# A change to a kernel

A Trainium2 kernel in raw Bass. Each change is traced through the code before it is run; then its result is given, and at the end why.

## The inputs

From the reference program:

~~~python
kernel_name = 'mk_seq_preln_d1_jaxref_r8_2db59b'
_drawn_inputs = setup_inputs
def setup_inputs(seed: int=0):
    np.random.seed(seed)
    _w = jnp.asarray
    def _L0_attn_setup():
        import jax, jax.numpy as jnp
        import numpy as np
        EMBED_DIM = 128
        key = jax.random.key(seed)
        ks = jax.random.split(key, 9)
        B, S, D = (4, 512, EMBED_DIM)
        s = 1.0 / np.sqrt(D)
        inp = {'x': jax.random.normal(ks[0], (B, S, D), dtype=jnp.float32)}
        names = ['q', 'k', 'v', 'out']
        for i, n in enumerate(names):
            inp[f'w_{n}'] = jax.random.uniform(ks[1 + 2 * i], (D, D), jnp.float32, -s, s)
            inp[f'b_{n}'] = jax.random.uniform(ks[2 + 2 * i], (D,), jnp.float32, -s, s)
        return inp
    _L0_attn_in = _L0_attn_setup()
    def _L0_ffn_setup():
        import jax, jax.numpy as jnp
        import numpy as np
        B, S, H, I, E = (2, 512, 128, 64, 8)
        key = jax.random.key(seed)
        ks = jax.random.split(key, 5)
        scale_h = 1.0 / np.sqrt(H)
        scale_i = 1.0 / np.sqrt(I)
        return {'hidden_states': jax.random.normal(ks[0], (B, S, H), dtype=jnp.float32), 'gate_w': jax.random.normal(ks[1], (E, H), dtype=jnp.float32) * scale_h, 'w_gate': jax.random.normal(ks[2], (E, I, H), dtype=jnp.float32) * scale_h, 'w_up': jax.random.normal(ks[3], (E, I, H), dtype=jnp.float32) * scale_h, 'w_down': jax.random.normal(ks[4], (E, H, I), dtype=jnp.float32) * scale_i}
    _L0_ffn_in = _L0_ffn_setup()
    _d = {'L0_attn_x': _L0_attn_in['x'], 'L0_attn_w_q': _L0_attn_in['w_q'], 'L0_attn_b_q': _L0_attn_in['b_q'], 'L0_attn_w_k': _L0_attn_in['w_k'], 'L0_attn_b_k': _L0_attn_in['b_k'], 'L0_attn_w_v': _L0_attn_in['w_v'], 'L0_attn_b_v': _L0_attn_in['b_v'], 'L0_attn_w_out': _L0_attn_in['w_out'], 'L0_attn_b_out': _L0_attn_in['b_out'], 'L0_ffn_gate_w': _L0_ffn_in['gate_w'], 'L0_ffn_w_gate': _L0_ffn_in['w_gate'], 'L0_ffn_w_up': _L0_ffn_in['w_up'], 'L0_ffn_w_down': _L0_ffn_in['w_down']}
    _x0 = _d['L0_attn_x']
    _d['L0_attn_x'] = jax.random.normal(jax.random.fold_in(jax.random.key(seed), 1), (8, 256, 128), dtype=_x0.dtype)
    del _x0
    return _d
def setup_inputs(seed=0):
    import zlib
    import numpy as np
    out = dict(_drawn_inputs(seed))
    spreads = {}
    factors = {'L0_attn_b_q': 4.869, 'L0_attn_b_k': 8.0}
    for name, (base, spread) in spreads.items():
        noise = np.random.default_rng([zlib.crc32(name.encode()), seed]).standard_normal(out[name].shape)
        drawn = base * np.exp(spread * noise) if base else spread * noise
        out[name] = jnp.asarray(drawn.astype(out[name].dtype))
    for name, factor in factors.items():
        out[name] = (out[name] * factor).astype(out[name].dtype)
    return out
~~~

## The kernel

This version passes the check below. Parts that the changes do not touch are left out, as marked.

~~~python
from contextlib import ExitStack
import concourse.bass as bass
from concourse import mybir
F32 = mybir.dt.float32
F32R = mybir.dt.float32r
BF16 = mybir.dt.bfloat16
ALU = mybir.AluOpType
ACT = mybir.ActivationFunctionType
AX_X = mybir.AxisListType.X
P = 128
D = 128
BATCHES, SEQ = 8, 256
EXPERTS, HIDDEN = 8, 64
BT = SEQ // P
TILES = BATCHES * BT
CHUNKS = EXPERTS * HIDDEN // P
PER_CHUNK = P // HIDDEN
SCALE = float(D) ** -0.5
EPS = 1e-5
PENALTY = -1e30
LOOPED = 3
AHEAD = 2 * BT
PAIRS = (BATCHES - LOOPED) // 2
WQ, WK, WV, WOT, BQ, BK, BV = 0, D, 2 * D, 3 * D, 4 * D, 4 * D + 1, 4 * D + 2
ATTN_COLS = 4 * D + 3
def layer_kernel(nc, x, attn_w, bo, gate_up_t, down_t, router_t, out):
    with ExitStack() as ctx:
        def sb(name, shape, dt=F32):
            return ctx.enter_context(nc.sbuf_tensor(name, shape, dt))
        def bank(name):
            return ctx.enter_context(nc.psum_tensor(name, [P, 512], F32))
        def sem(name):
            return ctx.enter_context(nc.semaphore(name))
        x_all = sb("x_all", [P, TILES, D])
        x_bias = sb("x_bias", [P, TILES, D])
        x_mid = sb("x_mid", [P, TILES, D])
        y_all = sb("y_all", [P, TILES, D])
        attn_sb = sb("attn_sb", [P, ATTN_COLS])
        bo_row = sb("bo_row", [1, D])
# ... lines 40 to 42 left out
        down_w = sb("down_w", [P, CHUNKS, D])
        router_w = sb("router_w", [P, EXPERTS])
        ident = sb("ident", [P, P])
        ones = sb("ones", [P, P])
        bv_wide = sb("bv_wide", [P, P])
        bq_wide = sb("bq_wide", [P, P])
# ... lines 49 to 56 left out
        out_bias = sb("out_bias", [P, D])
        qk_bias = sb("qk_bias", [P, 1])
# ... lines 59 to 93 left out
        hid_t = sb("hid_t", [P, 2, CHUNKS, SEQ])
        tanh_g = sb("tanh_g", [P, 2, SEQ])
        silu2 = sb("silu2", [P, 2, SEQ])
        turn_bank = bank("turn_bank")
# ... lines 98 to 100 left out
        attn_bank = bank("attn_bank")
        even_bank, odd_bank = bank("gate_up_even"), bank("gate_up_odd")
        down_bank = bank("down_bank")
        loop_banks = (even_bank, odd_bank, attn_bank, even_bank)
        wide_banks = (even_bank, odd_bank, score_bank, probs_bank)
        x_first_in, x_rest_in = sem("x_first_in"), sem("x_rest_in")
        attn_in, bo_in, gate_up_in, down_in, router_in = (
            sem("attn_in"), sem("bo_in"), sem("gate_up_in"), sem("down_in"), sem("router_in"))
        out_stored = sem("out_stored")
        filled, wide_set = sem("filled"), sem("wide_set")
        ident_set, penalty_set, prefer_set = sem("ident_set"), sem("penalty_set"), sem("prefer_set")
        m_multiplied, vo_w_multiplied, bias_multiplied = (
            sem("m_multiplied"), sem("vo_w_multiplied"), sem("bias_multiplied"))
        m_ready, vo_w_ready, bias_ready = sem("m_ready"), sem("vo_w_ready"), sem("bias_ready")
        split_hi, split_ready = sem("split_hi"), sem("split_ready")
        stats1_done, mv1_done, var1_done, rstd1_done, shift1_done = (
            sem("stats1_done"), sem("mv1_done"), sem("var1_done"), sem("rstd1_done"), sem("shift1_done"))
# ... lines 118 to 125 left out
        stats2_done, mv2_done, var2_done, rstd2_done, xm_done = (
            sem("stats2_done"), sem("mv2_done"), sem("var2_done"), sem("rstd2_done"), sem("xm_done"))
# ... lines 128 to 134 left out
        xs_done, xs_turned, xs_hi_ready, xs_lo_ready = (
            sem("xs_done"), sem("xs_turned"), sem("xs_hi_ready"), sem("xs_lo_ready"))
        gate_up_done, tanh_done, silu_done, hid_done = (
            sem("gate_up_done"), sem("tanh_done"), sem("silu_done"), sem("hid_done"))
        down_done, y_done = sem("down_done"), sem("y_done")
        x_dram = x.rearrange("b (h p) d -> p (b h) d", p=P)
        out_dram = out.rearrange("b (h p) d -> p (b h) d", p=P)
        def batch_tiles(buffer, b):
            return buffer[:, bass.ds(b * BT, BT), :]
        def tile_of(buffer, b, t):
            return buffer[:, bass.ds(b * BT + t, 1), :].rearrange("p a d -> p (a d)")
        def cols(t, width=P):
            return slice(t * width, (t + 1) * width)
        block = ctx.enter_context(nc.Block())
        @block.sync
        def _(sp):
            sp.dma_start(x_all[:, 0:AHEAD, :], x_dram[:, 0:AHEAD, :]).then_inc(x_first_in, 16)
            sp.dma_start(x_all[:, AHEAD:TILES, :], x_dram[:, AHEAD:TILES, :]).then_inc(x_rest_in, 16)
            sp.dma_start(down_w[:, :, :], down_t.rearrange("(c p) d -> p c d", p=P)).then_inc(down_in, 16)
            with sp.Fori(0, BATCHES) as h:
                sp.wait_ge(y_done, h + 1)
                sp.dma_start(batch_tiles(out_dram, h), batch_tiles(y_all, h)).then_inc(out_stored, 16)
            sp.wait_ge(out_stored, 16 * BATCHES)
        @block.gpsimd
        def _(pool):
            nc.gpsimd.memset(ident[:, :], 0.0).then_inc(ident_set, 1)
            pool.wait_ge(ident_set, 1)
            nc.gpsimd.affine_select(out=ident[:, :], in_=ident[:, :], compare_op=ALU.not_equal, fill=1.0,
                                    base=0, pattern=[[-1, P]], channel_multiplier=1).then_inc(ident_set, 1)
            def inverse_std1(lo, hi, step):
                pool.wait_ge(mv1_done, hi)
                nc.gpsimd.tensor_tensor(rstd1[:, lo:hi], mv1[:, lo:hi, 1], eps[:, lo:hi], ALU.add
                                        ).then_inc(var1_done, 1)
                pool.wait_ge(var1_done, step)
                nc.gpsimd.tensor_tensor(rstd1[:, lo:hi], rstd1[:, lo:hi], half_neg[:, lo:hi], ALU.pow
                                        ).then_inc(rstd1_done, 1)
            def inverse_std2(j, p):
                pool.wait_ge(mv2_done, j + 1)
                nc.gpsimd.tensor_tensor(var2[:, p, :], mv2[:, p, :, 1], eps[:, 0:BT], ALU.add
                                        ).then_inc(var2_done, 1)
                pool.wait_ge(var2_done, j + 1)
                nc.gpsimd.tensor_tensor(rstd2[:, p, :], var2[:, p, :], half_neg[:, 0:BT], ALU.pow
                                        ).then_inc(rstd2_done, 1)
            def normalise2(j, p):
                def spread(v):
                    return v.rearrange("p (t a) -> p t a", a=1).broadcast_to([P, BT, D])
                nc.gpsimd.tensor_tensor(centred[:, p, :, :], batch_tiles(x_mid, j), spread(mv2[:, p, :, 0]),
                                        ALU.subtract).then_inc(centred_done, 1)
                pool.wait_ge(centred_done, j + 1)
                nc.gpsimd.tensor_tensor(xm[:, p, :, :], centred[:, p, :, :], spread(rstd2[:, p, :]),
                                        ALU.mult).then_inc(xm_done, 1)
            def add_bias(i):
                bias = out_bias[:, :].rearrange("p (a d) -> p a d", a=1).broadcast_to([P, BT, D])
                nc.gpsimd.tensor_tensor(batch_tiles(x_bias, i), batch_tiles(x_all, i), bias, ALU.add
                                        ).then_inc(x_bias_ready, 1)
            pool.wait_ge(filled, 3)
            inverse_std1(0, AHEAD, 1)
            nc.gpsimd.memset(penalty[:, :, :, :], 0.0).then_inc(penalty_set, 1)
            pool.wait_ge(penalty_set, 1)
            nc.gpsimd.affine_select(out=penalty[:, :, :, :], in_=penalty[:, :, :, :], compare_op=ALU.not_equal,
                                    fill=PENALTY, base=0,
                                    pattern=[[-PER_CHUNK, CHUNKS], [-1, PER_CHUNK], [0, HIDDEN]],
                                    channel_multiplier=1).then_inc(penalty_set, 1)
            nc.gpsimd.iota(prefer[:, :, :], pattern=[[0, BT], [-1, EXPERTS]], base=EXPERTS,
                           channel_multiplier=0, allow_small_or_imprecise_dtypes=True).then_inc(prefer_set, 1)
            inverse_std1(AHEAD, LOOPED * BT, 2)
            inverse_std1(LOOPED * BT, TILES, 3)
            pool.wait_ge(x_rest_in, 16)
            pool.wait_ge(split_hi, 1)
            nc.gpsimd.tensor_tensor(gate_up_lo[:, :, :, :], gate_up[:, :, :, :],
                                    gate_up_hi[:, :, :, :].bitcast(F32), ALU.subtract).then_inc(split_ready, 1)
            pool.wait_ge(bias_ready, 1)
            for b in range(LOOPED):
                add_bias(b)
            for b in range(LOOPED):
# ... lines 210 to 220 left out
        def _(act):
            act.dma_start(attn_sb[:, :], attn_w).then_inc(attn_in, 16)
            act.dma_start(bo_row[:, :], bo).then_inc(bo_in, 16)
            act.dma_start(gate_up[:, :, :, :], gate_up_t.rearrange("d (a c p) -> d a c p", a=2, p=P)
                          ).then_inc(gate_up_in, 16)
            act.dma_start(router_w[:, :], router_t).then_inc(router_in, 16)
            nc.scalar.preload_act_table(ACT.Exp)
            def keep_vo_product():
                product = odd_bank
                act.wait_ge(vo_w_multiplied, 1)
                nc.scalar.activation(vo_sb[:, 0:D], product[:, 0:D], ACT.Copy)
                nc.scalar.activation(vo_sb[:, D:D + 1], product[:, D:D + 1], ACT.Copy, scale=SCALE
                                     ).then_inc(vo_w_ready, 1)
            def keep_biases():
                products = even_bank
                act.wait_ge(bias_multiplied, 1)
                nc.scalar.activation(qk_bias[:, :], products[:, D:D + 1], ACT.Copy, scale=SCALE)
                nc.scalar.activation(out_bias[:, :], products[:, 0:D], ACT.Copy).then_inc(bias_ready, 1)
            def normalise1(i, p):
                for t in range(BT):
                    tile = bass.ds(i * BT + t, 1)
                    last = nc.scalar.activation(xn[:, p, t, :], tile_of(x_all, i, t), ACT.Identity,
                                                scale=rstd1[:, tile], bias=shift1[:, tile])
                last.then_inc(xn_done, 1)
            def keep_xn(i, p, source=turn_bank):
                act.wait_ge(xn_turned, i + 1)
                nc.scalar.activation(xn_t[:, p, :], source[:, 0:SEQ], ACT.Copy).then_inc(xn_t_ready, 1)
            def keep_q(i, p, source=query_bank):
                act.wait_ge(q_multiplied, i + 1)
                nc.scalar.activation(q_t[:, p, :], source[:, 0:SEQ], ACT.Identity, scale=SCALE,
                                     bias=q_bias[:, 0:1]).then_inc(q_ready, 1)
            def keep_vo(i, p, source=probs_bank):
                act.wait_ge(vo_multiplied, i + 1)
                nc.scalar.activation(vo[:, p, :, :],
                                     source[:, 0:BT * (D + 1)].rearrange("p (t n) -> p t n", t=BT),
                                     ACT.Copy).then_inc(vo_ready, 1)
            def exponents(i, p, source=score_bank, tiles=range(BT)):
                act.wait_ge(bias_done, i + 1)
                for t in tiles:
                    last = nc.scalar.activation(probs[:, p, t, :], source[:, cols(t, SEQ)], ACT.Exp,
                                                bias=exp_bias[:, p, t:t + 1], accum_out=row_sum[:, p, t:t + 1])
                if t == BT - 1:
                    last.then_inc(exp_done, 1)
            def keep_probs(i, p, source=probs_bank):
                act.wait_ge(probs_turned, i + 1)
                nc.scalar.activation(probs_t[:, p, :, :], source[:, :].rearrange("p (j i) -> p j i", j=BT),
                                     ACT.Copy).then_inc(probs_t_ready, 1)
            def keep_xm(j, p):
                act.wait_ge(xm_turned, j + 1)
                nc.scalar.activation(xm_t[:, p, :], turn_bank[:, 0:SEQ], ACT.Copy).then_inc(xm_t_ready, 1)
            def exp_of_top(j, p):
                act.wait_ge(top_done, j + 1)
                nc.scalar.activation(exp_top[:, p, :], top[:, p, :], ACT.Exp, scale=-1.0).then_inc(top_exp_done, 1)
            def weigh_xm(j, p):
                act.wait_ge(route_w_done, j + 1)
                for t in range(BT):
                    last = nc.scalar.activation(xs[:, p, t, :], xm[:, p, t, :], ACT.Copy,
                                                scale=route_w[:, p, t:t + 1])
                last.then_inc(xs_done, 1)
            def keep_unrouted(j, p):
                act.wait_ge(unrouted_turned, j + 1)
                nc.scalar.activation(unrouted_t[:, p, :], query_bank[0:EXPERTS, 0:SEQ], ACT.Copy
                                     ).then_inc(unrouted_t_ready, 1)
            def round_xs(j, p):
                act.wait_ge(xs_turned, j + 1)
                nc.scalar.activation(xs_hi[:, p, :], turn_bank[:, 0:SEQ], ACT.Copy).then_inc(xs_hi_ready, 1)
            def tanh_of_gate(h, c, banks=loop_banks):
                act.wait_ge(gate_up_done, CHUNKS * h + c + 1)
                if c >= 2 or banks is wide_banks:
                    act.wait_ge(silu_done, CHUNKS * h + c - 1)
                nc.scalar.activation(tanh_g[:, c % 2, :], banks[c][:, 0:SEQ], ACT.Tanh, scale=0.5
                                     ).then_inc(tanh_done, 1)
            def round_weights():
                act.wait_ge(gate_up_in, 16)
                nc.scalar.activation(gate_up_hi[:, :, :, :], gate_up[:, :, :, :], ACT.Copy).then_inc(split_hi, 1)
            keep_vo_product()
            keep_xn(0, 0)
            keep_xn(1, 1, attn_bank)
            keep_q(0, 0)
            keep_vo(0, 0)
            round_weights()
            keep_biases()
            keep_q(1, 1, turn_bank)
            exponents(0, 0)
            keep_vo(1, 1, attn_bank)
            keep_xn(2, 0, even_bank)
            keep_probs(0, 0)
            keep_q(2, 0, odd_bank)
# ... lines 309 to 314 left out
            exp_of_top(0, 0)
            act.wait_ge(shift1_done, 1)
            act.wait_ge(xn_done, 3)
            normalise1(3, 1)
            weigh_xm(0, 0)
            keep_unrouted(0, 0)
            round_xs(0, 0)
            def one_pass(i, j, h, a, p):
                keep_xn(i, a, query_bank)
                keep_xm(j, a)
                tanh_of_gate(h, 0)
                keep_q(i, a)
                exp_of_top(j, a)
                keep_vo(i, a)
                tanh_of_gate(h, 1)
                exponents(i, a, tiles=[0])
                tanh_of_gate(h, 2)
                exponents(i, a, tiles=[1])
                tanh_of_gate(h, 3)
                weigh_xm(j, a)
                keep_probs(i, a)
                keep_unrouted(j, a)
                round_xs(j, a)
# ... lines 338 to 340 left out
                             1 - p, p)
                    normalise1(pair * 2 + (LOOPED + p + 1), p)
            one_pass(7, 5, 4, 1, 0)
            tanh_of_gate(5, 0, wide_banks)
            for j, h in ((6, 5), (7, 6)):
                keep_xm(j, j % 2)
                tanh_of_gate(h, 1, wide_banks)
                exp_of_top(j, j % 2)
                tanh_of_gate(h, 2, wide_banks)
                weigh_xm(j, j % 2)
                keep_unrouted(j, j % 2)
                tanh_of_gate(h, 3, wide_banks)
                round_xs(j, j % 2)
                tanh_of_gate(h + 1, 0, wide_banks)
            for c in range(1, CHUNKS):
                tanh_of_gate(7, c, wide_banks)
        @block.vector
        def _(dve):
            nc.vector.memset(eps[:, :], EPS).then_inc(filled, 1)
            nc.vector.memset(half_neg[:, :], -0.5).then_inc(filled, 1)
            nc.vector.memset(ones[:, :], 1.0).then_inc(filled, 1)
            def statistics1(lo, hi):
                for t in range(lo, hi):
                    nc.vector.bn_stats(stats1[:, t, :], x_all[:, t, :]).then_inc(stats1_done, 1)
                for t in range(lo, hi):
                    dve.wait_ge(stats1_done, t + 1)
                    nc.vector.bn_aggr(mv1[:, t, :], stats1[:, t, :]).then_inc(mv1_done, 1)
            def mean_shift(lo, hi):
                dve.wait_ge(rstd1_done, 3)
                nc.vector.scalar_tensor_tensor(out=shift1[:, lo:hi], in0=mv1[:, lo:hi, 0], scalar=-1.0,
                                               in1=rstd1[:, lo:hi], op0=ALU.mult, op1=ALU.mult
                                               ).then_inc(shift1_done, 1)
            def row_shift(i, p):
                dve.wait_ge(vo_ready, i + 1)
                nc.vector.tensor_scalar(shift[:, p, :], vo[:, p, :, D], qk_bias[:, 0:1], None, ALU.add
                                        ).then_inc(shift_done, 1)
            def row_maxima(i, p, source=score_bank):
                dve.wait_ge(scored, i + 1)
                nc.vector.tensor_reduce(neg_max[:, p, :], source[:, :].rearrange("p (t j) -> p t j", t=BT),
                                        AX_X, ALU.max, negate=True).then_inc(max_done, 1)
            def less_shift(i, p):
                dve.wait_ge(shift_done, i + 1)
                dve.wait_ge(max_done, i + 1)
                nc.vector.tensor_tensor(neg_max_less[:, p, :], neg_max[:, p, :], shift[:, p, :], ALU.subtract
                                        ).then_inc(less_done, 1)
            def exponent_bias(i, p):
                dve.wait_ge(less_done, i + 1)
                nc.vector.tensor_tensor(exp_bias[:, p, :], neg_max_less[:, p, :], shift[:, p, :], ALU.add
                                        ).then_inc(bias_done, 1)
            def row_inverse(i, p):
                dve.wait_ge(exp_done, i + 1)
                nc.vector.reciprocal(row_inv[:, p, :], row_sum[:, p, :]).then_inc(row_inv_done, 1)
            def add_attention(i, p, source=attn_bank):
                dve.wait_ge(x_bias_ready, i + 1)
                dve.wait_ge(row_inv_done, i + 1)
# ... lines 396 to 403 left out
            def statistics2(j, p):
                dve.wait_ge(x_mid_done, j + 1)
                carry_wait()
                for t in range(BT):
                    last = nc.vector.bn_stats(stats2[:, p, t, :], tile_of(x_mid, j, t))
                last.then_inc(stats2_done, 1)
            def moments2(j, p):
                dve.wait_ge(stats2_done, j + 1)
                carry_wait()
                for t in range(BT):
                    last = nc.vector.bn_aggr(mv2[:, p, t, :], stats2[:, p, t, :])
                last.then_inc(mv2_done, 1)
            def normalise1(i, p):
                for t in range(BT):
                    last = nc.vector.tensor_scalar(xn[:, p, t, :], x_all[:, i * BT + t, :],
                                                   mv1[:, i * BT + t, 0:1], rstd1[:, i * BT + t:i * BT + t + 1],
                                                   ALU.subtract, ALU.mult)
                last.then_inc(xn_done, 1)
            def choose_expert(j, p, source=query_bank):
                logits = source[:, 0:BT * EXPERTS].rearrange("p (t e) -> p t e", t=BT)
                def spread(v):
                    return v[:, p, :].rearrange("p (t a) -> p t a", a=1).broadcast_to([P, BT, EXPERTS])
                dve.wait_ge(logits_done, j + 1)
                nc.vector.tensor_reduce(top[:, p, :], logits, AX_X, ALU.max).then_inc(top_done, 1)
                dve.wait_ge(top_done, j + 1)
                nc.vector.tensor_tensor(is_top[:, p, :, :], logits, spread(top), ALU.is_equal
                                        ).then_inc(is_top_done, 1)
                dve.wait_ge(is_top_done, j + 1)
                nc.vector.tensor_tensor(ranked[:, p, :, :], is_top[:, p, :, :], prefer[:, :, :], ALU.mult
                                        ).then_inc(ranked_done, 1)
                dve.wait_ge(ranked_done, j + 1)
                nc.vector.tensor_reduce(first[:, p, :], ranked[:, p, :, :], AX_X, ALU.max).then_inc(first_done, 1)
                dve.wait_ge(first_done, j + 1)
                nc.vector.tensor_tensor(unrouted[:, p, :, :], ranked[:, p, :, :], spread(first), ALU.not_equal
                                        ).then_inc(unrouted_done, 1)
            def one_and_exp_of_top(j, p):
                dve.wait_ge(top_exp_done, j + 1)
                nc.vector.tensor_scalar(exp_top1[:, p, :], exp_top[:, p, :], 1.0, None, ALU.add
                                        ).then_inc(exp_top1_done, 1)
            def weight_of_expert(j, p):
                dve.wait_ge(exp_top1_done, j + 1)
                nc.vector.reciprocal(route_w[:, p, :], exp_top1[:, p, :]).then_inc(route_w_done, 1)
            def rest_of_xs(j, p):
                dve.wait_ge(xs_hi_ready, j + 1)
                nc.vector.tensor_tensor(xs_lo[:, p, :], turn_bank[:, 0:SEQ], xs_hi[:, p, :].bitcast(F32),
                                        ALU.subtract).then_inc(xs_lo_ready, 1)
            def hidden(h, p, c, banks=loop_banks):
                gate_up_bank = banks[c]
                dve.wait_ge(tanh_done, CHUNKS * h + c + 1)
                nc.vector.scalar_tensor_tensor(out=silu2[:, c % 2, :], in0=tanh_g[:, c % 2, :], scalar=1.0,
                                               in1=gate_up_bank[:, 0:SEQ], op0=ALU.add, op1=ALU.mult
                                               ).then_inc(silu_done, 1)
                dve.wait_ge(silu_done, CHUNKS * h + c + 1)
                nc.vector.scalar_tensor_tensor(out=hid_t[:, p, c, :], in0=gate_up_bank[:, SEQ:2 * SEQ], scalar=0.5,
                                               in1=silu2[:, c % 2, :], op0=ALU.mult, op1=ALU.mult
                                               ).then_inc(hid_done, 1)
            def add_experts(h):
                dve.wait_ge(down_done, h + 1)
                nc.vector.tensor_tensor(batch_tiles(y_all, h),
                                        down_bank[:, 0:BT * D].rearrange("p (t d) -> p t d", t=BT),
                                        batch_tiles(x_mid, h), ALU.add).then_inc(y_done, 1)
            def keep_m():
                dve.wait_ge(m_multiplied, 1)
                nc.vector.tensor_copy(m_sb[:, :], even_bank[:, 0:D]).then_inc(m_ready, 1)
                nc.vector.tensor_scalar(q_bias[:, :], even_bank[:, D:D + 1], SCALE, None, ALU.mult
                                        ).then_inc(m_ready, 1)
            dve.wait_ge(x_first_in, 16)
            statistics1(0, AHEAD)
            dve.wait_ge(attn_in, 16)
            nc.vector.tensor_copy(bv_wide[:, :], attn_sb[:, BV:BV + 1].broadcast_to([P, P])).then_inc(wide_set, 1)
            nc.vector.tensor_copy(bq_wide[:, :], attn_sb[:, BQ:BQ + 1].broadcast_to([P, P])).then_inc(wide_set, 1)
            keep_m()
            dve.wait_ge(rstd1_done, 1)
            normalise1(0, 0)
            normalise1(1, 1)
            dve.wait_ge(x_rest_in, 16)
            statistics1(AHEAD, LOOPED * BT)
            statistics1(LOOPED * BT, LOOPED * BT + 4)
            statistics1(LOOPED * BT + 4, TILES)
            row_maxima(0, 0)
            dve.wait_ge(bias_ready, 1)
            row_shift(0, 0)
            less_shift(0, 0)
            exponent_bias(0, 0)
            dve.wait_ge(rstd1_done, 2)
            normalise1(2, 0)
            row_maxima(1, 1, down_bank)
            row_shift(1, 1)
# ... lines 492 to 515 left out
            def one_pass(i, j, h, a, p):
                hidden(h, p, 0)
                choose_expert(j, a, attn_bank)
                row_maxima(i, a)
                row_shift(i, a)
                one_and_exp_of_top(j, a)
                less_shift(i, a)
                weight_of_expert(j, a)
                exponent_bias(i, a)
                hidden(h, p, 1)
                hidden(h, p, 2)
                hidden(h, p, 3)
                row_inverse(i, a)
                rest_of_xs(j, a)
# ... lines 530 to 537 left out
            one_pass(7, 5, 4, 1, 0)
            add_attention(7, 1)
            add_experts(4)
            hidden(5, 1, 0, wide_banks)
            statistics2(7, 1)
            moments2(7, 1)
            for j, h in ((6, 5), (7, 6)):
                choose_expert(j, j % 2)
                one_and_exp_of_top(j, j % 2)
                weight_of_expert(j, j % 2)
                hidden(h, h % 2, 1, wide_banks)
                hidden(h, h % 2, 2, wide_banks)
                rest_of_xs(j, j % 2)
                hidden(h, h % 2, 3, wide_banks)
                hidden(h + 1, 1 - h % 2, 0, wide_banks)
                add_experts(h)
            for c in range(1, CHUNKS):
                hidden(7, 1, c, wide_banks)
            add_experts(7)
        @block.tensor
        def _(pe):
            wq, wk, wv, wo_t = (attn_sb[:, w:w + D] for w in (WQ, WK, WV, WOT))
            def m_product():
                pe.wait_ge(attn_in, 16)
                nc.tensor.matmul(even_bank[:, 0:D], wq, wk, start=True, stop=True)
                nc.tensor.matmul(even_bank[:, D:D + 1], wk, attn_sb[:, BQ:BQ + 1], start=True, stop=True
                                 ).then_inc(m_multiplied, 1)
            def vo_product():
                nc.tensor.matmul(odd_bank[:, 0:D], wv, wo_t, start=True, stop=True)
                nc.tensor.matmul(odd_bank[:, D:D + 1], wq, attn_sb[:, BK:BK + 1], start=True, stop=True
                                 ).then_inc(vo_w_multiplied, 1)
            def bias_products():
                biases = even_bank
                pe.wait_ge(m_ready, 2)
                pe.wait_ge(wide_set, 2)
                nc.tensor.matmul(biases[:, D:D + 1], bq_wide[:, :], attn_sb[:, BK:BK + 1], start=True, stop=True)
                pe.wait_ge(filled, 3)
                pe.wait_ge(bo_in, 16)
                nc.tensor.matmul(biases[:, 0:D], bv_wide[:, :], wo_t, start=True, stop=False)
                nc.tensor.matmul(biases[:, 0:D], ones[0:1, :], bo_row[:, :], start=False, stop=True
                                 ).then_inc(bias_multiplied, 1)
            def turn(source, p, done, target=turn_bank):
                for t in range(BT):
                    last = nc.tensor.transpose(target[:, cols(t)], source[:, p, t, :], ident[:, :])
                last.then_inc(done, 1)
            def turn_xn(i, p, target=turn_bank):
                pe.wait_ge(xn_done, i + 1)
                turn(xn, p, xn_turned, target)
            def query(i, p, target=query_bank):
                pe.wait_ge(xn_t_ready, i + 1)
                nc.tensor.matmul(target[:, 0:SEQ], m_sb[:, :], xn_t[:, p, :], start=True, stop=True
                                 ).then_inc(q_multiplied, 1)
            def value(i, p, target=probs_bank):
                pe.wait_ge(xn_t_ready, i + 1)
                for t in range(BT):
                    last = nc.tensor.matmul(target[:, cols(t, D + 1)], xn_t[:, p, cols(t)], vo_sb[:, :],
                                            start=True, stop=True)
                last.then_inc(vo_multiplied, 1)
            def scores(i, p, target=score_bank):
                pe.wait_ge(q_ready, i + 1)
                for t in range(BT):
                    last = nc.tensor.matmul(target[:, cols(t, SEQ)], q_t[:, p, cols(t)], xn_t[:, p, :],
                                            start=True, stop=True)
                last.then_inc(scored, 1)
            def turn_probs(i, p, target=probs_bank):
                pe.wait_ge(vo_ready, i + 1)
                pe.wait_ge(exp_done, i + 1)
# ... lines 605 to 616 left out
            def turn_xm(j, p):
                pe.wait_ge(xm_done, j + 1)
                turn(xm, p, xm_turned)
            def logits(j, p, target=query_bank):
                pe.wait_ge(xm_t_ready, j + 1)
                for t in range(BT):
                    last = nc.tensor.matmul(target[:, cols(t, EXPERTS)], xm_t[:, p, cols(t)],
                                            router_w[:, :], start=True, stop=True)
                last.then_inc(logits_done, 1)
            def turn_unrouted(j, p):
                pe.wait_ge(unrouted_done, j + 1)
                for t in range(BT):
                    last = nc.tensor.transpose(query_bank[0:EXPERTS, cols(t)], unrouted[:, p, t, :], ident[:, :])
                last.then_inc(unrouted_turned, 1)
            def turn_xs(j, p):
                pe.wait_ge(xs_done, j + 1)
                turn(xs, p, xs_turned)
            def gate_and_up(h, p, c, banks=loop_banks):
                target = banks[c]
                if c == 0:
                    pe.wait_ge(xs_lo_ready, h + 1)
                    pe.wait_ge(unrouted_t_ready, h + 1)
                if banks is wide_banks:
                    pe.wait_ge(hid_done, max(CHUNKS * 5, CHUNKS * h + c + 1 - CHUNKS))
                elif banks[c] in banks[:c]:
                    pe.wait_ge(hid_done, CHUNKS * h + banks.index(banks[c]) + 1)
                for which in range(2):
                    half = target[:, cols(which, SEQ)]
                    w_hi, w_lo = gate_up_hi[:, which, c, :], gate_up_lo[:, which, c, :]
                    if which == 0:
                        nc.tensor.matmul(half, penalty[:, c, :, :].rearrange("e s i -> e (s i)"),
                                         unrouted_t[:, p, :], start=True, stop=False)
                    nc.tensor.matmul(half, w_lo, xs_hi[:, p, :], start=(which == 1), stop=False)
                    nc.tensor.matmul(half, w_hi, xs_lo[:, p, :], start=False, stop=False)
                    last = nc.tensor.matmul(half, w_hi, xs_hi[:, p, :], start=False, stop=True)
                last.then_inc(gate_up_done, 1)
            def down(h, p, t, chunks):
                pe.wait_ge(hid_done, CHUNKS * h + chunks[-1] + 1)
                for c in chunks:
                    last = nc.tensor.matmul(down_bank[:, cols(t)], hid_t[:, p, c, cols(t)], down_w[:, c, :],
                                            start=(c == 0), stop=(c == CHUNKS - 1))
                if t == BT - 1 and c == CHUNKS - 1:
                    last.then_inc(down_done, 1)
            every = list(range(CHUNKS))
            m_product()
            vo_product()
            pe.wait_ge(ident_set, 2)
            turn_xn(0, 0)
            turn_xn(1, 1, attn_bank)
            query(0, 0)
            pe.wait_ge(vo_w_ready, 1)
            value(0, 0)
            scores(0, 0)
            bias_products()
            query(1, 1, turn_bank)
            value(1, 1, attn_bank)
            scores(1, 1, down_bank)
            pe.wait_ge(bias_ready, 1)
            turn_xn(2, 0, even_bank)
            turn_probs(0, 0)
            query(2, 0, odd_bank)
            value(2, 0, turn_bank)
            attend(0, 0)
            scores(2, 0, even_bank)
# ... lines 681 to 693 left out
            def one_pass(i, j, h, a, p):
                pe.wait_ge(unrouted_t_ready, h + 1)
                turn_xn(i, a, query_bank)
                pe.wait_ge(xs_lo_ready, h + 1)
                turn_xm(j, a)
                gate_and_up(h, p, 0)
                query(i, a)
                pe.wait_ge(x_mid_done, i)
                logits(j, a, attn_bank)
                value(i, a)
                scores(i, a)
                gate_and_up(h, p, 1)
                pe.wait_ge(is_top_done, j + 1)
                gate_and_up(h, p, 2)
                gate_and_up(h, p, 3)
                turn_unrouted(j, a)
                down(h, p, 0, [0, 1])
                turn_probs(i, a)
                down(h, p, 0, [2])
                turn_xs(j, a)
                down(h, p, 0, [3])
                attend(i, a)
                down(h, p, 1, every)
            with pe.Fori(0, PAIRS) as pair:
                for p in range(2):
                    one_pass(pair * 2 + (LOOPED + p), pair * 2 + (LOOPED + p - 2), pair * 2 + (LOOPED + p - 3),
                             1 - p, p)
            one_pass(7, 5, 4, 1, 0)
            gate_and_up(5, 1, 0, wide_banks)
            for j, h in ((6, 5), (7, 6)):
                turn_xm(j, j % 2)
                gate_and_up(h, h % 2, 1, wide_banks)
                logits(j, j % 2)
                gate_and_up(h, h % 2, 2, wide_banks)
                gate_and_up(h, h % 2, 3, wide_banks)
                turn_unrouted(j, j % 2)
                turn_xs(j, j % 2)
                down(h, h % 2, 0, every[:-1])
                gate_and_up(h + 1, 1 - h % 2, 0, wide_banks)
                down(h, h % 2, 0, every[-1:])
                down(h, h % 2, 1, every)
            for c in every[1:]:
                gate_and_up(7, 1, c, wide_banks)
            pe.wait_ge(y_done, 7)
            down(7, 1, 0, every[:-1])
            down(7, 1, 0, every[-1:])
            down(7, 1, 1, every)
def kernel(**inputs):
    import numpy as np
    import concourse.bacc as bacc
# ... lines 744 to 760 left out
    for name, a in arrays.items():
        a = np.ascontiguousarray(a)
        sent[f"in_{name}"] = a
        args.append(nc.dram_tensor(f"in_{name}", a.shape, mybir.dt.from_np(a.dtype), kind="ExternalInput").ap())
    out = nc.dram_tensor("out_x", [BATCHES, SEQ, D], F32, kind="ExternalOutput").ap()
# ... lines 766 to 769 left out
~~~

## The check

Each version is built for the chip and then run in the instruction-level simulator with its race detector on. The run must end, and the outputs must be finite and agree with the reference within bounds. A version can fail by a data race, a semaphore race, a deadlock, NaN or inf, wrong values, a read of memory that it has not written, or a refusal by the build. The simulator fills memory that was never written with NaN and refuses most reads of bytes that still belong to an earlier tile.

## Change 1, to the kernel above

~~~diff
--- before.py
+++ after.py
@@ -102,6 +102,7 @@
         even_bank, odd_bank = bank("gate_up_even"), bank("gate_up_odd")
         down_bank = bank("down_bank")
         loop_banks = (even_bank, odd_bank, attn_bank, even_bank)
+        last_down_banks = (turn_bank, attn_bank)
         wide_banks = (even_bank, odd_bank, score_bank, probs_bank)
         x_first_in, x_rest_in = sem("x_first_in"), sem("x_rest_in")
         attn_in, bo_in, gate_up_in, down_in, router_in = (
@@ -109,9 +110,10 @@
         out_stored = sem("out_stored")
         filled, wide_set = sem("filled"), sem("wide_set")
         ident_set, penalty_set, prefer_set = sem("ident_set"), sem("penalty_set"), sem("prefer_set")
-        m_multiplied, vo_w_multiplied, bias_multiplied = (
-            sem("m_multiplied"), sem("vo_w_multiplied"), sem("bias_multiplied"))
-        m_ready, vo_w_ready, bias_ready = sem("m_ready"), sem("vo_w_ready"), sem("bias_ready")
+        m_multiplied, vo_w_multiplied = sem("m_multiplied"), sem("vo_w_multiplied")
+        qk_bias_multiplied, out_bias_multiplied = sem("qk_bias_multiplied"), sem("out_bias_multiplied")
+        m_ready, vo_w_ready = sem("m_ready"), sem("vo_w_ready")
+        qk_bias_ready, out_bias_ready = sem("qk_bias_ready"), sem("out_bias_ready")
         split_hi, split_ready = sem("split_hi"), sem("split_ready")
         stats1_done, mv1_done, var1_done, rstd1_done, shift1_done = (
             sem("stats1_done"), sem("mv1_done"), sem("var1_done"), sem("rstd1_done"), sem("shift1_done"))
@@ -151,9 +153,11 @@
             sp.dma_start(x_all[:, 0:AHEAD, :], x_dram[:, 0:AHEAD, :]).then_inc(x_first_in, 16)
             sp.dma_start(x_all[:, AHEAD:TILES, :], x_dram[:, AHEAD:TILES, :]).then_inc(x_rest_in, 16)
             sp.dma_start(down_w[:, :, :], down_t.rearrange("(c p) d -> p c d", p=P)).then_inc(down_in, 16)
-            with sp.Fori(0, BATCHES) as h:
+            with sp.Fori(0, BATCHES - 1) as h:
                 sp.wait_ge(y_done, h + 1)
                 sp.dma_start(batch_tiles(out_dram, h), batch_tiles(y_all, h)).then_inc(out_stored, 16)
+            sp.wait_ge(y_done, BATCHES - 1 + BT)
+            sp.dma_start(batch_tiles(out_dram, BATCHES - 1), batch_tiles(y_all, BATCHES - 1)).then_inc(out_stored, 16)
             sp.wait_ge(out_stored, 16 * BATCHES)
         @block.gpsimd
         def _(pool):
@@ -188,7 +192,8 @@
                 nc.gpsimd.tensor_tensor(batch_tiles(x_bias, i), batch_tiles(x_all, i), bias, ALU.add
                                         ).then_inc(x_bias_ready, 1)
             pool.wait_ge(filled, 3)
-            inverse_std1(0, AHEAD, 1)
+            inverse_std1(0, BT, 1)
+            inverse_std1(BT, AHEAD, 2)
             nc.gpsimd.memset(penalty[:, :, :, :], 0.0).then_inc(penalty_set, 1)
             pool.wait_ge(penalty_set, 1)
             nc.gpsimd.affine_select(out=penalty[:, :, :, :], in_=penalty[:, :, :, :], compare_op=ALU.not_equal,
@@ -197,13 +202,13 @@
                                     channel_multiplier=1).then_inc(penalty_set, 1)
             nc.gpsimd.iota(prefer[:, :, :], pattern=[[0, BT], [-1, EXPERTS]], base=EXPERTS,
                            channel_multiplier=0, allow_small_or_imprecise_dtypes=True).then_inc(prefer_set, 1)
-            inverse_std1(AHEAD, LOOPED * BT, 2)
-            inverse_std1(LOOPED * BT, TILES, 3)
+            inverse_std1(AHEAD, LOOPED * BT, 3)
+            inverse_std1(LOOPED * BT, TILES, 4)
             pool.wait_ge(x_rest_in, 16)
             pool.wait_ge(split_hi, 1)
             nc.gpsimd.tensor_tensor(gate_up_lo[:, :, :, :], gate_up[:, :, :, :],
                                     gate_up_hi[:, :, :, :].bitcast(F32), ALU.subtract).then_inc(split_ready, 1)
-            pool.wait_ge(bias_ready, 1)
+            pool.wait_ge(out_bias_ready, 1)
             for b in range(LOOPED):
                 add_bias(b)
             for b in range(LOOPED):
@@ -231,11 +236,12 @@
                 nc.scalar.activation(vo_sb[:, 0:D], product[:, 0:D], ACT.Copy)
                 nc.scalar.activation(vo_sb[:, D:D + 1], product[:, D:D + 1], ACT.Copy, scale=SCALE
                                      ).then_inc(vo_w_ready, 1)
-            def keep_biases():
-                products = even_bank
-                act.wait_ge(bias_multiplied, 1)
-                nc.scalar.activation(qk_bias[:, :], products[:, D:D + 1], ACT.Copy, scale=SCALE)
-                nc.scalar.activation(out_bias[:, :], products[:, 0:D], ACT.Copy).then_inc(bias_ready, 1)
+            def keep_qk_bias():
+                act.wait_ge(qk_bias_multiplied, 1)
+                nc.scalar.activation(qk_bias[:, :], even_bank[:, 0:1], ACT.Copy, scale=SCALE).then_inc(qk_bias_ready, 1)
+            def keep_out_bias():
+                act.wait_ge(out_bias_multiplied, 1)
+                nc.scalar.activation(out_bias[:, :], odd_bank[:, 0:D], ACT.Copy).then_inc(out_bias_ready, 1)
             def normalise1(i, p):
                 for t in range(BT):
                     tile = bass.ds(i * BT + t, 1)
@@ -297,11 +303,12 @@
             keep_xn(0, 0)
             keep_xn(1, 1, attn_bank)
             keep_q(0, 0)
+            keep_qk_bias()
             keep_vo(0, 0)
             round_weights()
-            keep_biases()
             keep_q(1, 1, turn_bank)
             exponents(0, 0)
+            keep_out_bias()
             keep_vo(1, 1, attn_bank)
             keep_xn(2, 0, even_bank)
             keep_probs(0, 0)
@@ -341,19 +348,24 @@
                              1 - p, p)
                     normalise1(pair * 2 + (LOOPED + p + 1), p)
             one_pass(7, 5, 4, 1, 0)
+            keep_xm(6, 0)
             tanh_of_gate(5, 0, wide_banks)
+            exp_of_top(6, 0)
+            tanh_of_gate(5, 1, wide_banks)
             for j, h in ((6, 5), (7, 6)):
-                keep_xm(j, j % 2)
-                tanh_of_gate(h, 1, wide_banks)
-                exp_of_top(j, j % 2)
+                weigh_xm(j, j % 2)
                 tanh_of_gate(h, 2, wide_banks)
-                weigh_xm(j, j % 2)
                 keep_unrouted(j, j % 2)
                 tanh_of_gate(h, 3, wide_banks)
                 round_xs(j, j % 2)
                 tanh_of_gate(h + 1, 0, wide_banks)
-            for c in range(1, CHUNKS):
-                tanh_of_gate(7, c, wide_banks)
+                if j == 6:
+                    keep_xm(7, 1)
+                tanh_of_gate(h + 1, 1, wide_banks)
+                if j == 6:
+                    exp_of_top(7, 1)
+            tanh_of_gate(7, 2, wide_banks)
+            tanh_of_gate(7, 3, wide_banks)
         @block.vector
         def _(dve):
             nc.vector.memset(eps[:, :], EPS).then_inc(filled, 1)
@@ -366,7 +378,7 @@
                     dve.wait_ge(stats1_done, t + 1)
                     nc.vector.bn_aggr(mv1[:, t, :], stats1[:, t, :]).then_inc(mv1_done, 1)
             def mean_shift(lo, hi):
-                dve.wait_ge(rstd1_done, 3)
+                dve.wait_ge(rstd1_done, 4)
                 nc.vector.scalar_tensor_tensor(out=shift1[:, lo:hi], in0=mv1[:, lo:hi, 0], scalar=-1.0,
                                                in1=rstd1[:, lo:hi], op0=ALU.mult, op1=ALU.mult
                                                ).then_inc(shift1_done, 1)
@@ -414,6 +426,7 @@
                     last = nc.vector.bn_aggr(mv2[:, p, t, :], stats2[:, p, t, :])
                 last.then_inc(mv2_done, 1)
             def normalise1(i, p):
+                dve.wait_ge(rstd1_done, i + 1)
                 for t in range(BT):
                     last = nc.vector.tensor_scalar(xn[:, p, t, :], x_all[:, i * BT + t, :],
                                                    mv1[:, i * BT + t, 0:1], rstd1[:, i * BT + t:i * BT + t + 1],
@@ -457,6 +470,11 @@
                 nc.vector.scalar_tensor_tensor(out=hid_t[:, p, c, :], in0=gate_up_bank[:, SEQ:2 * SEQ], scalar=0.5,
                                                in1=silu2[:, c % 2, :], op0=ALU.mult, op1=ALU.mult
                                                ).then_inc(hid_done, 1)
+            def add_last_experts():
+                for t, source in enumerate(last_down_banks):
+                    dve.wait_ge(down_done, BATCHES + t)
+                    nc.vector.tensor_tensor(y_all[:, TILES - BT + t, :], source[:, cols(t)],
+                                            x_mid[:, TILES - BT + t, :], ALU.add).then_inc(y_done, 1)
             def add_experts(h):
                 dve.wait_ge(down_done, h + 1)
                 nc.vector.tensor_tensor(batch_tiles(y_all, h),
@@ -468,24 +486,23 @@
                 nc.vector.tensor_scalar(q_bias[:, :], even_bank[:, D:D + 1], SCALE, None, ALU.mult
                                         ).then_inc(m_ready, 1)
             dve.wait_ge(x_first_in, 16)
-            statistics1(0, AHEAD)
+            statistics1(0, BT)
+            statistics1(BT, AHEAD)
             dve.wait_ge(attn_in, 16)
             nc.vector.tensor_copy(bv_wide[:, :], attn_sb[:, BV:BV + 1].broadcast_to([P, P])).then_inc(wide_set, 1)
             nc.vector.tensor_copy(bq_wide[:, :], attn_sb[:, BQ:BQ + 1].broadcast_to([P, P])).then_inc(wide_set, 1)
+            normalise1(0, 0)
             keep_m()
-            dve.wait_ge(rstd1_done, 1)
-            normalise1(0, 0)
             normalise1(1, 1)
             dve.wait_ge(x_rest_in, 16)
             statistics1(AHEAD, LOOPED * BT)
             statistics1(LOOPED * BT, LOOPED * BT + 4)
             statistics1(LOOPED * BT + 4, TILES)
+            dve.wait_ge(qk_bias_ready, 1)
+            row_shift(0, 0)
             row_maxima(0, 0)
-            dve.wait_ge(bias_ready, 1)
-            row_shift(0, 0)
             less_shift(0, 0)
             exponent_bias(0, 0)
-            dve.wait_ge(rstd1_done, 2)
             normalise1(2, 0)
             row_maxima(1, 1, down_bank)
             row_shift(1, 1)
@@ -538,22 +555,28 @@
             one_pass(7, 5, 4, 1, 0)
             add_attention(7, 1)
             add_experts(4)
-            hidden(5, 1, 0, wide_banks)
             statistics2(7, 1)
             moments2(7, 1)
+            choose_expert(6, 0)
+            one_and_exp_of_top(6, 0)
+            weight_of_expert(6, 0)
+            hidden(5, 1, 0, wide_banks)
             for j, h in ((6, 5), (7, 6)):
-                choose_expert(j, j % 2)
-                one_and_exp_of_top(j, j % 2)
-                weight_of_expert(j, j % 2)
                 hidden(h, h % 2, 1, wide_banks)
+                rest_of_xs(j, j % 2)
                 hidden(h, h % 2, 2, wide_banks)
-                rest_of_xs(j, j % 2)
                 hidden(h, h % 2, 3, wide_banks)
                 hidden(h + 1, 1 - h % 2, 0, wide_banks)
-                add_experts(h)
-            for c in range(1, CHUNKS):
-                hidden(7, 1, c, wide_banks)
-            add_experts(7)
+                if j == 6:
+                    choose_expert(7, 1)
+                    one_and_exp_of_top(7, 1)
+                    weight_of_expert(7, 1)
+                    add_experts(5)
+            hidden(7, 1, 1, wide_banks)
+            hidden(7, 1, 2, wide_banks)
+            add_experts(6)
+            hidden(7, 1, 3, wide_banks)
+            add_last_experts()
         @block.tensor
         def _(pe):
             wq, wk, wv, wo_t = (attn_sb[:, w:w + D] for w in (WQ, WK, WV, WOT))
@@ -566,16 +589,18 @@
                 nc.tensor.matmul(odd_bank[:, 0:D], wv, wo_t, start=True, stop=True)
                 nc.tensor.matmul(odd_bank[:, D:D + 1], wq, attn_sb[:, BK:BK + 1], start=True, stop=True
                                  ).then_inc(vo_w_multiplied, 1)
-            def bias_products():
-                biases = even_bank
+            def qk_bias_product():
                 pe.wait_ge(m_ready, 2)
                 pe.wait_ge(wide_set, 2)
-                nc.tensor.matmul(biases[:, D:D + 1], bq_wide[:, :], attn_sb[:, BK:BK + 1], start=True, stop=True)
+                nc.tensor.matmul(even_bank[:, 0:1], bq_wide[:, :], attn_sb[:, BK:BK + 1], start=True, stop=True
+                                 ).then_inc(qk_bias_multiplied, 1)
+            def out_bias_product():
+                pe.wait_ge(vo_w_ready, 1)
+                nc.tensor.matmul(odd_bank[:, 0:D], bv_wide[:, :], wo_t, start=True, stop=False)
                 pe.wait_ge(filled, 3)
                 pe.wait_ge(bo_in, 16)
-                nc.tensor.matmul(biases[:, 0:D], bv_wide[:, :], wo_t, start=True, stop=False)
-                nc.tensor.matmul(biases[:, 0:D], ones[0:1, :], bo_row[:, :], start=False, stop=True
-                                 ).then_inc(bias_multiplied, 1)
+                nc.tensor.matmul(odd_bank[:, 0:D], ones[0:1, :], bo_row[:, :], start=False, stop=True
+                                 ).then_inc(out_bias_multiplied, 1)
             def turn(source, p, done, target=turn_bank):
                 for t in range(BT):
                     last = nc.tensor.transpose(target[:, cols(t)], source[:, p, t, :], ident[:, :])
@@ -650,12 +675,12 @@
                     nc.tensor.matmul(half, w_hi, xs_lo[:, p, :], start=False, stop=False)
                     last = nc.tensor.matmul(half, w_hi, xs_hi[:, p, :], start=False, stop=True)
                 last.then_inc(gate_up_done, 1)
-            def down(h, p, t, chunks):
+            def down(h, p, t, chunks, target=down_bank):
                 pe.wait_ge(hid_done, CHUNKS * h + chunks[-1] + 1)
                 for c in chunks:
-                    last = nc.tensor.matmul(down_bank[:, cols(t)], hid_t[:, p, c, cols(t)], down_w[:, c, :],
+                    last = nc.tensor.matmul(target[:, cols(t)], hid_t[:, p, c, cols(t)], down_w[:, c, :],
                                             start=(c == 0), stop=(c == CHUNKS - 1))
-                if t == BT - 1 and c == CHUNKS - 1:
+                if c == CHUNKS - 1 and (t == BT - 1 or target is not down_bank):
                     last.then_inc(down_done, 1)
             every = list(range(CHUNKS))
             m_product()
@@ -664,16 +689,18 @@
             turn_xn(0, 0)
             turn_xn(1, 1, attn_bank)
             query(0, 0)
+            qk_bias_product()
             pe.wait_ge(vo_w_ready, 1)
             value(0, 0)
             scores(0, 0)
-            bias_products()
             query(1, 1, turn_bank)
             value(1, 1, attn_bank)
+            out_bias_product()
             scores(1, 1, down_bank)
-            pe.wait_ge(bias_ready, 1)
+            pe.wait_ge(qk_bias_ready, 1)
             turn_xn(2, 0, even_bank)
             turn_probs(0, 0)
+            pe.wait_ge(out_bias_ready, 1)
             query(2, 0, odd_bank)
             value(2, 0, turn_bank)
             attend(0, 0)
@@ -719,25 +746,33 @@
                     one_pass(pair * 2 + (LOOPED + p), pair * 2 + (LOOPED + p - 2), pair * 2 + (LOOPED + p - 3),
                              1 - p, p)
             one_pass(7, 5, 4, 1, 0)
+            turn_xm(6, 0)
             gate_and_up(5, 1, 0, wide_banks)
+            logits(6, 0)
+            gate_and_up(5, 1, 1, wide_banks)
             for j, h in ((6, 5), (7, 6)):
-                turn_xm(j, j % 2)
-                gate_and_up(h, h % 2, 1, wide_banks)
-                logits(j, j % 2)
                 gate_and_up(h, h % 2, 2, wide_banks)
                 gate_and_up(h, h % 2, 3, wide_banks)
                 turn_unrouted(j, j % 2)
                 turn_xs(j, j % 2)
-                down(h, h % 2, 0, every[:-1])
                 gate_and_up(h + 1, 1 - h % 2, 0, wide_banks)
-                down(h, h % 2, 0, every[-1:])
-                down(h, h % 2, 1, every)
-            for c in every[1:]:
-                gate_and_up(7, 1, c, wide_banks)
-            pe.wait_ge(y_done, 7)
-            down(7, 1, 0, every[:-1])
-            down(7, 1, 0, every[-1:])
-            down(7, 1, 1, every)
+                if j == 6:
+                    turn_xm(7, 1)
+                    down(h, h % 2, 0, every[:-1])
+                    gate_and_up(h + 1, 1 - h % 2, 1, wide_banks)
+                    logits(7, 1)
+                    down(h, h % 2, 0, every[-1:])
+                    down(h, h % 2, 1, every)
+            pe.wait_ge(y_done, 6)
+            down(6, 0, 0, every[:-1])
+            gate_and_up(7, 1, 1, wide_banks)
+            down(6, 0, 0, every[-1:])
+            gate_and_up(7, 1, 2, wide_banks)
+            gate_and_up(7, 1, 3, wide_banks)
+            down(6, 0, 1, every)
+            for c in every:
+                for t, target in enumerate(last_down_banks):
+                    down(7, 1, t, [c], target)
 def kernel(**inputs):
     import numpy as np
     import concourse.bacc as bacc
~~~

### Trace

1. Hunks, in order.
   - `last_down_banks = (turn_bank, attn_bank)` is added.
   - The bias semaphores split into `qk_bias_*` and `out_bias_*`.
   - The store loop runs 7 trips, then one store after `y_done` 9.
   - `inverse_std1` gets 4 steps, and waits on `rstd1_done` are renumbered.
   - ACT: `keep_biases` splits, reading `even_bank` col 0 and `odd_bank`; the tail is reordered.
   - DVE: `normalise1` gains its own wait, `normalise1(0, 0)` goes ahead of `keep_m`, the tail is reordered, and `add_last_experts` is new.
   - PE: the bias product splits, `down` gets a target, and the tail moves `turn_xm(6, 0)`, `logits(6, 0)` and later groups earlier.

2. Statistics counts. `statistics1(0, 2)` brings `mv1_done` to 2, and `inverse_std1(0, BT, 1)` waits for 2. The next range waits for 4, then 6, then 16. `var1_done` steps are 1, 2, 3, 4, and `rstd1_done` ends at 4. DVE `normalise1` appears with i = 0, 1, 2 and waits for 1, 2, 3. Batches 3 to 7 are normalised on ACT: `normalise1(3, 1)`, then `pair * 2 + (LOOPED + p + 1)` = 4 to 7. So no wait for 5 or more is printed. `mean_shift` waits for 4, which is the last increment. The counts agree.

3. Is `m_sb` still written before `query(0, 0)`, now that `normalise1(0, 0)` precedes `keep_m`? `query(0, 0)` waits only on `xn_t_ready` 1, but PE has already passed `turn_xn(1, 1, attn_bank)`, which waits for `xn_done` 2. That increment comes from `normalise1(1, 1)`, which DVE issues after `keep_m`; the Trainium skill's PSUM page makes the VectorE queue strict FIFO. `qk_bias_product` further waits for `m_ready` 2. Closed by `normalise1(1, 1)` standing after `keep_m()`.

4. Split bias banks. The write of `even_bank[:, 0:1]` follows `m_ready` 2, so DVE has finished reading M. ACT reads it and raises `qk_bias_ready`; the next writer, `turn_xn(2, 0, even_bank)`, follows `pe.wait_ge(qk_bias_ready, 1)`. `odd_bank[:, 0:D]` is written after `vo_w_ready`, read by `keep_out_bias`, and next written by `query(2, 0, odd_bank)` after `out_bias_ready`. `bv_wide` is covered by the earlier `wide_set` 2 wait on PE. DVE reads `qk_bias` after its own wait, and Pool reads `out_bias` after `out_bias_ready`.

5. Could the prologue lock? ACT's `keep_qk_bias` needs a PE product placed right after `query(0, 0)`, and that product needs only DVE work that is already queued. `exponents(0, 0)` needs `exponent_bias(0, 0)`, which needs `vo_ready` 1, `scored` 1 and `qk_bias_ready`, none behind `exponents`. `keep_out_bias` needs `out_bias_product`, which PE reaches after `value(1, 1)`, whose inputs are ready. No cycle.

6. Tail start on PE. The old order was `gate_and_up(5, 1, 0, wide_banks)` and then `turn_xm(6, 0)`. The first carries, for c == 0, `pe.wait_ge(xs_lo_ready, h + 1)`, that is 6. The new order is `turn_xm(6, 0)` first. Its only wait is `pe.wait_ge(xm_done, j + 1)` = 7, and `turn` writes `turn_bank[:, 0:256]`. What does `turn_bank` hold at that moment? In `one_pass(7, 5, 4, 1, 0)`, `turn_xs(5, 1)` wrote it. ACT's `round_xs(5, 1)` reads it, then DVE's `rest_of_xs(5, 1)` reads `turn_bank[:, 0:SEQ]` and raises `xs_lo_ready` to 6.

7. Does some other wait on PE imply those reads ended? After `turn_xs(5, 1)`, PE runs `down(4, 0, 0, [3])`, `attend(7, 1)` and `down(4, 0, 1, every)`. The `down` waits are `hid_done` 20, raised by `hidden(h, p, 3)`, which DVE issues before `row_inverse` and `rest_of_xs`. The `xs_lo_ready` wait inside that pass is `h + 1` = 5, for batch 4. `attend` is left out; the probabilities it consumes come from `keep_probs(7, 1)`, which ACT issues before `round_xs(5, 1)`. So no printed PE wait covers the two reads.

8. Could `xm_done` 7 imply it? It comes from Pool's `normalise2(6, 0)`, which stands behind `inverse_std2(6, 0)` and its wait for `mv2_done` 7, that is `moments2(6, ...)`. The printed tail calls `moments2` only for batch 7, after `one_pass(7, ...)`, so batch 6 was handled in the left-out loop lines, before that last pass on DVE. The x of batch 6 is also finished by then: PE waits `x_mid_done` 7 within the pass. Thus `mv2_done` 7 precedes `rest_of_xs(5, 1)` in DVE order and gives nothing. Part of Pool's loop is left out; the xm slot it refills last belonged to batch 4, so slot reuse does not call for a wait on batch 5's split.

9. Consequence. PE's transposes of batch 6 can write `turn_bank` while ACT or DVE still reads batch 5's xs there. The Trainium skill's PSUM page says different engines on one bank and quadrant at once collide with no arbitration, so this is a conflict as well as an overwrite. The steady pass shows the need: it places `pe.wait_ge(xs_lo_ready, h + 1)` directly before `turn_xm(j, a)`. The moved tail call has no equivalent.

10. The second moved call, `turn_xm(7, 1)`, stands after `gate_and_up(6, 0, 0, wide_banks)`, which waits for `xs_lo_ready` 7. That one closes. `logits(6, 0)` writes `query_bank` after the `unrouted_t_ready` 6 wait in `gate_and_up(5, 1, 0)`; `logits(7, 1)` follows the wait for 7.

11. Tail cycles. DVE's `choose_expert(6, 0)` before `hidden(5, 1, 0)` needs `logits_done` 7, and PE reaches it without new hidden counts: `gate_and_up(5, 1, 0)` waits for `hid_done` 20. `rest_of_xs(6, 0)` after `hidden(5, 1, 1)` needs `round_xs(6, 0)`; ACT's `tanh_of_gate(5, 3)` before it waits for `silu_done` 22, which `hidden(5, 1, 1)` gives. `gate_and_up(6, 0, 0)` waits for `hid_done` 21. The j = 7 trip has the same form. No cycle.

12. Last batch. `down_done` reaches 7 through batch 6, then 8 and 9 from the two banks; `add_last_experts` waits for 8 and 9. `y_done` ends at 7 + 2 = 9, which SP awaits. `turn_bank` is free by the `xs_lo_ready` 8 wait; `attn_bank` was read by `add_attention(7, 1)`, ahead of the hidden counts PE waits on. `down(6, ...)` follows `y_done` 6. All close.

13. One fault remains: `turn_xm(6, 0)` overwrites `turn_bank` with nothing ordering it after `round_xs(5, 1)` and `rest_of_xs(5, 1)`. Counts and cycles are sound, so the run should get that far, and the detector should report the unordered PSUM accesses before any value comparison.

Verdict before the run: it fails with a data race (chance of passing: 8 in 100).

### Result

The version failed with a data race.

~~~text
PsumBankConflict: PSUM bank conflict (core 0): PE WRITE(turn_bank) and the earlier Activation READ(turn_bank) both use PSUM bank 0, partitions 0-31, and nothing orders them: the earlier instruction is Activation instruction #123 and engine PE is only synchronized with Activation instructions through #121.
Prior Instruction I-463 : ACT Activation wait:S[xs_turned]>=6 out=[dt.float32r@xs_hi_set+256:[[512, 128], [1, 256]]] in=[dt.float32@turn_bank_set:[[512, 128], [1, 256]], 0, 1, 0] func=ActivationFunctionType.Copy  update:S[xs_hi_ready]++1
Current Instruction I-1430 :  PE Matmult wait:S[xm_done]>=7 out=[dt.float32@turn_bank_set:[[512, 128], [1, 128]]] in=[dt.float32@ident_set:[[128, 128], [1, 128]], dt.float32@xm_set:[[512, 128], [1, 128]]] start_tensor_calc=True stop_tensor_calc=True is_transpose=True tile_size=(128, 128) tile_position=(0, 0) 
~~~

## Trying a fix

Steps 6 to 9 found this: the PE write waiting for `xm_done` 7 is `turn_xm(6, 0)`, and the Activation read waiting for `xs_turned` 6 is `round_xs(5, 1)`. An `xs_lo_ready` 6 wait before the call covers that read and DVE's `rest_of_xs(5, 1)`.

~~~diff
--- before.py
+++ after.py
@@ -747,4 +747,5 @@
                              1 - p, p)
             one_pass(7, 5, 4, 1, 0)
+            pe.wait_ge(xs_lo_ready, 6)
             turn_xm(6, 0)
             gate_and_up(5, 1, 0, wide_banks)
~~~

`rest_of_xs(5, 1)` raises `xs_lo_ready` to 6 after its own read and after waiting for `xs_hi_ready` 6, so both readers precede the transposes. Its inputs come from PE work already issued, so no cycle forms, and `gate_and_up(5, 1, 0, wide_banks)` needed the same count anyway. The remaining risk is a second fault later in the reordered tail, which the stop hid; the printed counts and bank uses there appear to close. Chance of passing: 90 in 100.

The patched version passed the check.

The run confirms that the wait for 6 orders both readers before `turn_xm(6, 0)`, and that no second fault which the check can find was hidden behind the stop; the patched version was not run on a chip. The patch cures the fault. It gives up only the overlap of batch 6's transposes with those reads. The second moved call, `turn_xm(7, 1)`, needs no mend, since `gate_and_up(6, 0, 0, wide_banks)` before it waits for `xs_lo_ready` 7.

## Why change 1 failed

The rule comes from the message and from the Trainium skill's PSUM page: two engines on one bank and quadrant must be ordered, and the hardware does not arbitrate. Before the change, the c == 0 wait of `gate_and_up(5, 1, 0, wide_banks)` stood ahead of the transpose and protected `turn_bank`.

A chip could be harmed too: overlap raises `PSUM_COLLISION`, and a transpose landing before the reads finish replaces xs with batch 6's data. Whether they meet in time on a chip is not run.

The trace in hindsight. The forecast of the trace was right, by the reported cause. Steps 6, 7 and 9 decided it and hold. Recounted: `h + 1` = 6, `xm_done` 7, `hid_done` 20 and 21, `silu_done` 22 and `y_done` 9 agree with the code.

Steps 7 and 8 leaned on left-out lines (`attend`, part of Pool's loop); the message settles that none of them orders PE after the Activation read. The patched version, which differs from the failing one by one wait, settles for the simulator that the prologue, the reordered tail and the last batch's banks (steps 2 to 5 and 10 to 12) pass the check together; no run tested those hunks singly.

To carry over. When a PE call is moved ahead of another in a hand-synchronized kernel, list the waits inside the call it passes, and check whether any of them was what kept the moved call's PSUM bank from being overwritten before its ACT and DVE readers finished.
